# A change to a kernel

A Trainium2 kernel in raw Bass. Each change is traced through the code before it is run; then its result is given, and at the end why.

## The inputs

From the reference program:

~~~python
kernel_name = 'mk_cond_seq_d1_seqx_r4_af4df1'
~~~

The reference program's inputs, by name, type and shape:

~~~text
x: float32 [16, 256, 256]
cond_1024: float32 [16, 256]
L0_cond_ln_g: float32 [256]
L0_cond_ln_b: float32 [256]
L0_cond_Wg: float32 [256, 256]
L0_cond_bg: float32 [256]
L0_cond_Wb: float32 [256, 256]
L0_cond_bb: float32 [256]
L0_cond_Wqkv: float32 [768, 256]
L0_cond_bqkv: float32 [768]
L0_cond_Wp: float32 [256, 256]
L0_cond_bp: float32 [256]
L0_cond_W1: float32 [1024, 256]
L0_cond_b1: float32 [1024]
L0_cond_W2: float32 [256, 1024]
L0_cond_b2: float32 [256]
~~~

## The kernel

This version passes the check below.

~~~python
from contextlib import ExitStack
import concourse.bass as bass
from concourse import mybir
F32 = mybir.dt.float32
F32R = mybir.dt.float32r
F16 = mybir.dt.float16
BF16 = mybir.dt.bfloat16
ALU = mybir.AluOpType
ACT = mybir.ActivationFunctionType
AX = mybir.AxisListType
P = 128
B, N, D, H = 16, 256, 256, 16
HD = D // H
KT = D // P
TT = N // P
HH = H // 2
EPS = 1e-5
ROWS = 4 * HD + 2
VC = 2 * HD
LAG = 3
LEAD = 1
PR = 8
S_MT1, S_Q, S_K, S_MT0, S_AT, S_V, S_P, S_XT = 1, 2, 3, 7, 8, 8, 10, 13
WARM = 14
NSTK = 9
S_O1, S_O0 = 3, 11
def cond_block(nc, x, condT, vectors, WgT, WbT, WqkvT, WpT, bp, out):
    gb_dram = nc.dram_tensor("gb_rows", (B, 2 * D), F32, kind="Internal").ap()
    with ExitStack() as ctx:
        def sb(name, shape, dt=F32):
            return ctx.enter_context(nc.sbuf_tensor(name, shape, dt))
        def pb(name):
            return ctx.enter_context(nc.psum_tensor(name, [P, 512], F32))
        def sem(name):
            return ctx.enter_context(nc.semaphore(name))
        wqkv = sb("wqkv", [P, KT, 3 * D])
        wqkv_h = sb("wqkv_h", [P, KT, 3 * D], F32R)
        wqkv_l = sb("wqkv_l", [P, KT, 3 * D], F32R)
        wp = sb("wp", [P, KT, D])
        wp_h = sb("wp_h", [P, KT, D], F32R)
        wp_l = sb("wp_l", [P, KT, D], F32R)
        wg = sb("wg", [P, KT, D])
        wb = sb("wb", [P, KT, D])
        cond = sb("cond", [P, KT, B])
        vrows = sb("vrows", [7 * KT, P])
        vecs = sb("vecs", [P, 7, KT])
        row = sb("row", [1, 3 * D])
        row_l = sb("row_l", [1, 3 * D], F32R)
        rows = sb("rows", [P, 3 * D], F32R)
        ones_r = sb("ones_r", [P, N], F32R)
        ones = sb("ones", [P, P])
        ident = sb("ident", [P, P])
        zrows = sb("zrows", [2 * HH, N])
        zeros = sb("zeros", [P, 512], BF16)
        bv16 = sb("bv16", [P, KT])
        gT = sb("gT", [P, KT, B])
        bT = sb("bT", [P, KT, B])
        gfull = sb("gfull", [P, KT, B])
        bfull = sb("bfull", [P, KT, B])
        gbrow = sb("gbrow", [B, 2 * D])
        xa = sb("xa", [P, 2, TT, D])
        stats = sb("stats", [P, TT, 6])
        mv = sb("mv", [P, TT, 2])
        pause = sb("pause", [P, 1])
        vare = sb("vare", [P, 2, TT])
        rstd = sb("rstd", [P, 2, TT])
        minus_half = sb("minus_half", [P, 2, TT])
        xn = sb("xn", [P, TT, D])
        gcol = sb("gcol", [P, KT])
        bcol = sb("bcol", [P, KT])
        hT = sb("hT", [P, KT, N])
        hT_h = sb("hT_h", [P, 2, KT, N], F32R)
        hT_l = sb("hT_l", [P, 2, KT, N], F32R)
        qk_h = sb("qk_h", [P, 2, 2, 2, N], F32R)
        qk_l = sb("qk_l", [P, 2, 2, 2, N], F32R)
        qst = sb("qst", [P, 2, H, N], F32R)
        kst = sb("kst", [P, 2, H, N], F32R)
        v_st = sb("v_st", [P, 2, TT, H, VC])
        mx = sb("mx", [P, 2, 2, P])
        m_h = sb("m_h", [HH * TT, 2, P], F32R)
        m_l = sb("m_l", [HH * TT, 2, P], F32R)
        p32 = sb("p32", [P, PR, KT * N])
        oT = sb("oT", [P, 2, 2 * N])
        rec = sb("rec", [P, 2, TT, HH, 1])
        att = sb("att", [P, TT, D])
        aT_h = sb("aT_h", [P, KT, N], F32R)
        aT_l = sb("aT_l", [P, KT, N], F32R)
        xd = sb("xd", [P, 2, TT, D])
        gb = sb("gb", [P, 2, 2 * D])
        h1 = sb("h1", [P, TT, D])
        stats2 = sb("stats2", [P, TT, 6])
        mv2 = sb("mv2", [P, TT, 2])
        h1b = sb("h1b", [P, TT, D])
        y = sb("y", [P, 2, TT, D])
        st_ps = [pb("st0"), pb("st1")]
        sa_ps = [pb("sa0"), pb("sa1")]
        pv_ps = [pb("pv0"), pb("pv1")]
        m0, m1 = pb("m0"), pb("m1")
        small_in = sem("small_in")
        wqkv_in = sem("wqkv_in")
        wp_in = sem("wp_in")
        x_in = [sem("x_in0"), sem("x_in1")]
        xd_in = [sem("xd_in0"), sem("xd_in1")]
        stack_in = [[sem(f"stack_in{g}{p}") for p in range(2)] for g in range(2)]
        max_in = [[sem(f"max_in{g}{p}") for p in range(2)] for g in range(2)]
        ones_in = sem("ones_in")
        qk_row_in = sem("qk_row_in")
        out_row_in = sem("out_row_in")
        y_out = [sem("y_out0"), sem("y_out1")]
        gb_out = sem("gb_out")
        ident_zero = sem("ident_zero")
        ident_ready = sem("ident_ready")
        zeros_ready = sem("zeros_ready")
        pad_k_zero = sem("pad_k_zero")
        pad_1_zero = sem("pad_1_zero")
        rows_zero = sem("rows_zero")
        mx_zero = sem("mx_zero")
        pad_v_zero = sem("pad_v_zero")
        wqkvh_ready = sem("wqkvh_ready")
        wph_ready = sem("wph_ready")
        wqkvl_ready = sem("wqkvl_ready")
        wpl_ready = sem("wpl_ready")
        vecT_done = sem("vecT_done")
        vecs_ready = sem("vecs_ready")
        bv16_ready = sem("bv16_ready")
        gammaT_done = sem("gammaT_done")
        gT_ready = sem("gT_ready")
        gfull_ready = sem("gfull_ready")
        gbrow_done = sem("gbrow_done")
        gbrow_ready = sem("gbrow_ready")
        brow_done = sem("brow_done")
        brow_ready = sem("brow_ready")
        rowh_ready = sem("rowh_ready")
        rowl_ready = sem("rowl_ready")
        consts_ready = sem("consts_ready")
        v_step = sem("v_step")
        rstd_ready = sem("rstd_ready")
        xn_ready = sem("xn_ready")
        xnT_done = sem("xnT_done")
        hT_ready = sem("hT_ready")
        hTh_ready = sem("hTh_ready")
        hTl_ready = sem("hTl_ready")
        gcol_ready = sem("gcol_ready")
        q_done = sem("q_done")
        k_done = sem("k_done")
        qh_ready = sem("qh_ready")
        kh_ready = sem("kh_ready")
        ql_ready = sem("ql_ready")
        kl_ready = sem("kl_ready")
        v_done = sem("v_done")
        v_ready = sem("v_ready")
        sa_done = sem("sa_done")
        max_done = sem("max_done")
        mT_done = sem("mT_done")
        mh_ready = sem("mh_ready")
        ml_ready = sem("ml_ready")
        st_done = sem("st_done")
        exp_done = sem("exp_done")
        pv_done = sem("pv_done")
        oT_ready = sem("oT_ready")
        o_done = sem("o_done")
        rec_ready = sem("rec_ready")
        att_ready = sem("att_ready")
        attT_done = sem("attT_done")
        aTh_ready = sem("aTh_ready")
        aTl_ready = sem("aTl_ready")
        proj_done = sem("proj_done")
        h1_ready = sem("h1_ready")
        ln2_step = sem("ln2_step")
        h1b_ready = sem("h1b_ready")
        y_ready = sem("y_ready")
        def wait(eng, s, value):
            if value > 0:
                eng.wait_ge(s, value)
        def raw(ap):
            return ap.bitcast(F32)
        def has(a):
            return 0 <= a < B
        def first(a):
            return a == 0
        def half(a):
            return a // 2
        def par(a):
            return a % 2
        def steps(body, first=-2, last=B + 1):
            for b in range(first, last):
                body(b)
        x_t = x.rearrange("b (p t) d -> b p t d", p=P)
        out_t = out.rearrange("b (p t) d -> b p t d", p=P)
        block = ctx.enter_context(nc.Block())
        @block.sync
        def _(sp):
            sp.dma_start(xa[:, 0], x_t[0]).then_inc(x_in[0], 16)
            for dst, src in [
                (vrows[:], vectors),
                (cond[:], condT.rearrange("(k p) n -> p k n", p=P)),
                (wg[:], WgT.rearrange("(k p) n -> p k n", p=P)),
                (wb[:], WbT.rearrange("(k p) n -> p k n", p=P)),
                (row[:, 0:2 * D], vectors[4 * KT:6 * KT, :].rearrange("(a r) n -> a (r n)", a=1)),
                (row[:, 2 * D:3 * D], bp.rearrange("(a n) -> a n", a=1)),
            ]:
                sp.dma_start(dst, src).then_inc(small_in, 16)
            sp.dma_start(wqkv[:], WqkvT.rearrange("(k p) n -> p k n", p=P)).then_inc(wqkv_in, 16)
            sp.dma_start(xa[:, 1], x_t[1]).then_inc(x_in[1], 16)
            sp.dma_start(wp[:], WpT.rearrange("(k p) n -> p k n", p=P)).then_inc(wp_in, 16)
            sp.wait_ge(rowl_ready, 1)
            sp.dma_start(raw(rows[1:2, 0:2 * D]), raw(row_l[:, 0:2 * D])).then_inc(qk_row_in, 16)
            sp.wait_ge(consts_ready, 4)
            sp.wait_ge(pad_k_zero, 1)
            sp.wait_ge(pad_1_zero, 2)
            sp.dma_start(raw(kst[4 * HD:ROWS]).rearrange("r p h n -> r (p h n)"), ones[:]).then_inc(ones_in, 16)
            sp.wait_ge(gbrow_ready, 1)
            sp.dma_start(gb_dram, gbrow[:]).then_inc(gb_out, 16)
            sp.wait_ge(rowl_ready, 2)
            sp.dma_start(raw(rows[1:2, 2 * D:3 * D]), raw(row_l[:, 2 * D:3 * D])).then_inc(out_row_in, 16)
            sp.wait_ge(gb_out, 16)
            def stack(a, g, t):
                if not has(a):
                    return
                if first(a):
                    sp.wait_ge(pad_v_zero, 1)
                wait(sp, st_done, 16 * (a - 2) + HH * (g + 1))
                wait(sp, (ql_ready, kl_ready)[t], 1 * a + 1)
                s, p = stack_in[g][par(a)], par(a)
                dst, hi, lo = (qst, kst)[t], qk_h[:, p, t, g, :], qk_l[:, p, t, g, :]
                for r, src in enumerate((hi, lo, hi, lo) if t == 0 else (hi, hi, lo, lo)):
                    sp.dma_start(raw(dst[r * HD:(r + 1) * HD, p, g * HH:(g + 1) * HH, :]),
                                 raw(src)).then_inc(s, 16)
                if t == 0:
                    sp.dma_start(raw(qst[4 * HD:ROWS, p, g * HH:(g + 1) * HH, :]), zrows[:]).then_inc(s, 16)
            def maxima(a, g):
                if not has(a):
                    return
                wait(sp, ml_ready, 2 * a + g + 1)
                p = par(a)
                for r, m in ((0, m_h), (1, m_l)):
                    sp.dma_start(raw(qst[4 * HD + r:4 * HD + r + 1, p, g * HH:(g + 1) * HH, :])
                                 .rearrange("a h (t n) -> a (h t) n", t=TT),
                                 raw(m[:, g, :])).then_inc(max_in[g][p], 16)
            def step(b):
                stack(b + 1, 1, 0)
                stack(b + 1, 1, 1)
                maxima(b, 1)
                if has(b + 4):
                    wait(sp, xn_ready, 1 * (b + 2) + 1)
                    sp.dma_start(xa[:, par(b + 4)], x_t[b + 4]).then_inc(x_in[par(b + 4)], 16)
                stack(b + 2, 0, 0)
                maxima(b + 1, 0)
                stack(b + 2, 0, 1)
                if has(b):
                    wait(sp, y_ready, 1 * (b - 2) + 1)
                    sp.dma_start(xd[:, par(b)], x_t[b]).then_inc(xd_in[par(b)], 16)
                    sp.dma_start(gb[:, par(b)], gb_dram[b].rearrange("(a n) -> a n", a=1)
                                 .broadcast_to([P, 2 * D])).then_inc(xd_in[par(b)], 16)
                if has(b - 2):
                    wait(sp, y_ready, 1 * (b - 2) + 1)
                    sp.dma_start(out_t[b - 2], y[:, par(b - 2)]).then_inc(y_out[par(b - 2)], 16)
            steps(step, last=B + 2)
            for p in range(2):
                sp.wait_ge(y_out[p], 16 * (B // 2))
        @block.gpsimd
        def _(pool):
            pool.memset(ident[:], 0.0).then_inc(ident_zero, 1)
            pool.wait_ge(ident_zero, 1)
            pool.affine_select(out=ident[:], in_=ident[:], compare_op=ALU.not_equal, fill=1.0, base=0,
                               pattern=[[-1, P]], channel_multiplier=1).then_inc(ident_ready, 1)
            def step(b):
                for h in range(H):
                    if h == 4:
                        one, two = has(b + 3), has(b - 2)
                        if one:
                            wait(pool, v_step, 3 * (b + 3) + 3)
                            wait(pool, xn_ready, 1 * (b + 3))
                        if two:
                            wait(pool, ln2_step, 4 * (b - 2) + 3)
                            wait(pool, y_ready, 1 * (b - 2))
                        which = slice(0 if one else 1, 2 if two else 1)
                        pool.tensor_tensor(rstd[:, which], vare[:, which], minus_half[:, which],
                                           ALU.pow).then_inc(rstd_ready, 1)
                    if h == 1 and has(b - 2):
                        wait(pool, h1_ready, 1 * (b - 2) + 1)
                        wait(pool, y_ready, 1 * (b - 3) + 1)
                        pool.tensor_tensor(h1b[:], h1[:],
                                           gb[:, par(b - 2), D:2 * D].rearrange("p (a n) -> p a n", a=1)
                                           .broadcast_to([P, TT, D]), ALU.add).then_inc(h1b_ready, 1)
            pool.memset(raw(kst[:, 0]), 0.0).then_inc(pad_k_zero, 1)
            pool.memset(raw(rows[:]), 0.0).then_inc(rows_zero, 1)
            pool.memset(mx[:].rearrange("p a g c -> p (a g c)"), 0.0).then_inc(mx_zero, 1)
            step(-3)
            steps(step, last=B + 2)
        @block.scalar
        def _(act):
            def high_h(a, k):
                if not has(a):
                    return
                wait(act, xnT_done, 1 * a + 1)
                wait(act, v_done, 1 * (a - 2) + 1)
                nc.scalar.activation(hT_h[:, par(a), k, :], m0[:, k * N:(k + 1) * N], ACT.Identity,
                                     bias=bcol[:, k:k + 1], scale=gcol[:, k:k + 1]).then_inc(hTh_ready, 1)
            def high_max(a, g, ps):
                wait(act, mT_done, 2 * a + g + 1)
                wait(act, max_in[g][1 - par(a)], 32 * half(a - 1) + 32)
                nc.scalar.activation(m_h[:, g, :], ps[0:HH * TT, 0:P], ACT.Copy, scale=-1.0).then_inc(mh_ready, 1)
            def evict_out(a, g):
                if not has(a):
                    return
                wait(act, pv_done, 4 * a + 2 * g + 2)
                wait(act, o_done, 2 * (a - 1) + g + 1)
                nc.scalar.activation(oT[:, g, :], pv_ps[g][:], ACT.Copy).then_inc(oT_ready, 1)
            def step(b):
                for h in range(H):
                    if h == S_O1:
                        evict_out(b - 1, 1)
                    if h == S_O0:
                        evict_out(b, 0)
                    if h == S_Q + 4 and has(b + 2):
                        a = b + 2
                        wait(act, q_done, 1 * a + 1)
                        wait(act, stack_in[1][par(a)], 16 * NSTK * half(a))
                        wait(act, stack_in[0][par(a)], 16 * NSTK * half(a))
                        nc.scalar.activation(qk_h[:, par(a), 0].rearrange("p g n -> p (g n)"), m0[:],
                                             ACT.Copy).then_inc(qh_ready, 1)
                    if h == S_K + 4 and has(b + 2):
                        a = b + 2
                        wait(act, k_done, 1 * a + 1)
                        nc.scalar.activation(qk_h[:, par(a), 1].rearrange("p g n -> p (g n)"), m1[:],
                                             ACT.Copy).then_inc(kh_ready, 1)
                    if h == S_AT + 1 and has(b - 1):
                        wait(act, attT_done, 1 * (b - 1) + 1)
                        wait(act, proj_done, 1 * (b - 2) + 1)
                        nc.scalar.activation(aT_h[:].rearrange("p k n -> p (k n)"), m1[:],
                                             ACT.Copy).then_inc(aTh_ready, 1)
                    if h == S_V + 4 and has(b + 1):
                        a = b + 1
                        wait(act, v_done, 1 * a + 1)
                        wait(act, pv_done, 4 * (a - 1))
                        nc.scalar.activation(v_st[:, par(a), :, :, 0:HD],
                                             m0[:].rearrange("p (t h d) -> p t h d", t=TT, h=H),
                                             ACT.Copy).then_inc(v_ready, 1)
                    if h == S_MT1 + 1 and has(b):
                        high_max(b, 1, m1)
                    if h == S_MT0 + 1 and has(b + 1):
                        high_max(b + 1, 0, m0)
                    if h == S_XT + 1 and has(b + 3):
                        a = b + 3
                        wait(act, xnT_done, 1 * a + 1)
                        wait(act, gcol_ready, 1 * a + 1)
                        wait(act, hTl_ready, 1 * a)
                        for k in range(KT):
                            o = nc.scalar.activation(hT[:, k, :], m0[:, k * N:(k + 1) * N], ACT.Identity,
                                                     bias=bcol[:, k:k + 1], scale=gcol[:, k:k + 1])
                        o.then_inc(hT_ready, 1)
                    if h == 15:
                        high_h(b + 3, 0)
                        high_h(b + 3, 1)
                    if has(b):
                        i = 16 * b + h
                        wait(act, st_done, i + 1)
                        if h % 4 == 0:
                            wait(act, pv_done, 4 * b + h // 4 + 1 - PR // 4)
                        nc.scalar.activation(p32[:, h % PR, :], st_ps[h % 2][:], ACT.Exp).then_inc(exp_done, 1)
            act.wait_ge(consts_ready, 1)
            for pad in (kst, qst):
                nc.scalar.activation(pad[:, 1].rearrange("p h n -> p (h n)"),
                                     ones[:, 0:1].broadcast_to([P, H * N]), ACT.Copy, scale=0.0).then_inc(pad_1_zero, 1)
            act.wait_ge(wqkv_in, 16)
            nc.scalar.activation(wqkv_h[:], wqkv[:], ACT.Copy).then_inc(wqkvh_ready, 1)
            step(-3)
            act.wait_ge(wp_in, 16)
            nc.scalar.activation(wp_h[:], wp[:], ACT.Copy).then_inc(wph_ready, 1)
            steps(step)
        @block.vector
        def _(dve):
            def maximum(a, h):
                if not has(a):
                    return
                wait(dve, sa_done, 16 * a + h + 1)
                wait(dve, mT_done, 2 * (a - 2) + h // HH + 1)
                if first(a) and h == 0:
                    dve.wait_ge(mx_zero, 1)
                dve.tensor_reduce(mx[:, par(a), h // HH, (h % HH) * TT:(h % HH + 1) * TT],
                                  sa_ps[h % 2][:].rearrange("p (t n) -> p t n", t=TT),
                                  AX.X, ALU.max).then_inc(max_done, 1)
            def low_max(a, g):
                if not has(a):
                    return
                wait(dve, mh_ready, 2 * a + g + 1)
                dve.scalar_tensor_tensor(out=m_l[:, g, :], in0=(m0 if g == 0 else m1)[0:HH * TT, 0:P], scalar=-1.0,
                                         in1=m_h[:, g, :], op0=ALU.mult, op1=ALU.subtract).then_inc(ml_ready, 1)
            def normalise(a, g, stage):
                if not has(a):
                    return
                sums = pv_ps[g][:].rearrange("p (t h d) -> p t h d", t=TT, h=HH)
                if stage == 0:
                    wait(dve, o_done, 2 * a + g + 1)
                    dve.reciprocal(rec[:, g], sums[:, :, :, HD:HD + 1]).then_inc(rec_ready, 1)
                if stage == 1:
                    wait(dve, rec_ready, 2 * a + g + 1)
                    wait(dve, attT_done, 1 * (a - 1) + 1)
                    dve.tensor_tensor(att[:, :, g * P:(g + 1) * P].rearrange("p t (h d) -> p t h d", h=HH),
                                      sums[:, :, :, 0:HD], rec[:, g].broadcast_to([P, TT, HH, HD]),
                                      ALU.mult).then_inc(att_ready, 1)
            def low_qk(a, t, ps, hi_ready, lo_ready):
                if not has(a):
                    return
                wait(dve, hi_ready, 1 * a + 1)
                if t == 0:
                    wait(dve, stack_in[1][par(a)], 16 * NSTK * half(a))
                    wait(dve, stack_in[0][par(a)], 16 * NSTK * half(a))
                dve.tensor_tensor(qk_l[:, par(a), t].rearrange("p g n -> p (g n)"), ps[:],
                                  qk_h[:, par(a), t].rearrange("p g n -> p (g n)"),
                                  ALU.subtract).then_inc(lo_ready, 1)
            def norm1(a, stage):
                if not has(a):
                    return
                if stage == 0:
                    wait(dve, x_in[par(a)], 16 * (half(a) + 1))
                    for t in range(TT):
                        o = dve.bn_stats(stats[:, t, :], xa[:, par(a), t, :])
                    o.then_inc(v_step, 1)
                if stage == 1:
                    wait(dve, v_step, 3 * a + 1)
                    dve.memset(pause[:], 0.0)
                    for t in range(TT):
                        o = dve.bn_aggr(mv[:, t, :], stats[:, t, :])
                    o.then_inc(v_step, 1)
                if stage == 2:
                    wait(dve, v_step, 3 * a + 2)
                    dve.tensor_scalar(vare[:, 0], mv[:, :, 1], EPS, None, ALU.add).then_inc(v_step, 1)
                if stage == 3:
                    wait(dve, rstd_ready, 1 * a + 1)
                    wait(dve, xnT_done, 1 * a)
                    for t in range(TT):
                        o = dve.tensor_scalar(xn[:, t, :], xa[:, par(a), t, :], mv[:, t, 0:1], rstd[:, 0, t:t + 1],
                                              ALU.subtract, ALU.mult)
                    o.then_inc(xn_ready, 1)
                if stage == 4:
                    wait(dve, hTh_ready, 2 * a)
                    dve.tensor_copy(gcol[:], gfull[:, :, a])
                    dve.tensor_copy(bcol[:], bfull[:, :, a]).then_inc(gcol_ready, 1)
            def low_h(a, in_set_up=False):
                if not has(a) or first(a) != in_set_up:
                    return
                wait(dve, hTh_ready, 2 * a + 2)
                dve.tensor_tensor(hT_l[:, par(a)], hT[:], hT_h[:, par(a)], ALU.subtract).then_inc(hTl_ready, 1)
            def low_att(a):
                if not has(a):
                    return
                wait(dve, aTh_ready, 1 * a + 1)
                dve.tensor_tensor(aT_l[:].rearrange("p k n -> p (k n)"), m1[:],
                                  aT_h[:].rearrange("p k n -> p (k n)"), ALU.subtract).then_inc(aTl_ready, 1)
            def residual(a, stage):
                if not has(a):
                    return
                if stage == 0:
                    wait(dve, proj_done, 1 * a + 1)
                    wait(dve, xd_in[par(a)], 32 * (half(a) + 1))
                    wait(dve, h1b_ready, 1 * a)
                    dve.tensor_tensor(h1[:].rearrange("p t n -> p (t n)"), m1[:],
                                      xd[:, par(a)].rearrange("p t n -> p (t n)"), ALU.add).then_inc(h1_ready, 1)
                if stage == 1:
                    wait(dve, h1_ready, 1 * a + 1)
                    for t in range(TT):
                        o = dve.bn_stats(stats2[:, t, :], h1[:, t, :])
                    o.then_inc(ln2_step, 1)
                if stage == 2:
                    wait(dve, ln2_step, 4 * a + 1)
                    dve.memset(pause[:], 0.0)
                    for t in range(TT):
                        o = dve.bn_aggr(mv2[:, t, :], stats2[:, t, :])
                    o.then_inc(ln2_step, 1)
                if stage == 3:
                    wait(dve, ln2_step, 4 * a + 2)
                    dve.tensor_scalar(vare[:, 1], mv2[:, :, 1], EPS, None, ALU.add).then_inc(ln2_step, 1)
                if stage == 4:
                    wait(dve, y_out[par(a)], 16 * half(a))
                    for t in range(TT):
                        o = dve.scalar_tensor_tensor(out=y[:, par(a), t, :], in0=h1[:, t, :], scalar=mv2[:, t, 0:1],
                                                     in1=gb[:, par(a), 0:D], op0=ALU.subtract, op1=ALU.mult)
                    o.then_inc(ln2_step, 1)
                if stage == 5:
                    wait(dve, ln2_step, 4 * a + 4)
                    wait(dve, rstd_ready, 1 * a + 6)
                    wait(dve, h1b_ready, 1 * a + 1)
                    for t in range(TT):
                        o = dve.scalar_tensor_tensor(out=y[:, par(a), t, :], in0=y[:, par(a), t, :],
                                                     scalar=rstd[:, 1, t:t + 1], in1=h1b[:, t, :],
                                                     op0=ALU.mult, op1=ALU.add)
                    o.then_inc(y_ready, 1)
            def step(b):
                between = {
                    (0, 0): [lambda: residual(b - 2, 2)],
                    (0, 1): [lambda: low_h(b + 2), lambda: residual(b - 2, 3)],
                    (2, 0): [lambda: norm1(b + 3, 0), lambda: low_max(b, 1)],
                    (2, 1): [lambda: norm1(b + 3, 1)],
                    (4, 0): [lambda: residual(b - 2, 4), lambda: norm1(b + 3, 2)],
                    (5, 0): [lambda: normalise(b - 1, 1, 0)],
                    (5, 1): [lambda: normalise(b - 1, 1, 1)],
                    (6, 1): [lambda: low_qk(b + 2, 0, m0, qh_ready, ql_ready)],
                    (7, 1): [lambda: low_qk(b + 2, 1, m1, kh_ready, kl_ready)],
                    (8, 1): [lambda: low_max(b + 1, 0), lambda: residual(b - 2, 5)],
                    (9, 1): [lambda: low_att(b - 1)],
                    (11, 0): [lambda: norm1(b + 3, 3)],
                    (11, 1): [lambda: norm1(b + 3, 4)],
                    (13, 0): [lambda: normalise(b, 0, 0)],
                    (13, 1): [lambda: normalise(b, 0, 1)],
                    (14, 1): [lambda: residual(b - 1, 0)],
                    (15, 0): [lambda: residual(b - 1, 1)],
                }
                for h in range(H):
                    for part in between.get((h, 0), []):
                        part()
                    i = h + LEAD
                    maximum(b + 1 + i // H, i % H)
                    for part in between.get((h, 1), []):
                        part()
            dve.memset(ones[:], 1.0).then_inc(consts_ready, 1)
            dve.memset(minus_half[:], -0.5).then_inc(consts_ready, 1)
            dve.memset(raw(ones_r[:]), 1.0).then_inc(consts_ready, 1)
            dve.memset(zrows[:], 0.0).then_inc(consts_ready, 1)
            dve.memset(v_st[:, :, :, :, HD:VC].rearrange("p a t h d -> p (a t h) d"), D ** 0.5).then_inc(consts_ready, 1)
            dve.memset(raw(qst[:, 0]), 0.0).then_inc(pad_v_zero, 1)
            dve.memset(zeros[:], 0.0).then_inc(zeros_ready, 1)
            for stage in range(3):
                norm1(0, stage)
            dve.wait_ge(small_in, 16 * 6)
            dve.wait_ge(rows_zero, 1)
            dve.tensor_copy(rows[0:1, 0:2 * D], row[:, 0:2 * D]).then_inc(rowh_ready, 1)
            norm1(0, 3)
            dve.wait_ge(rowh_ready, 1)
            dve.tensor_tensor(row_l[:, 0:2 * D], row[:, 0:2 * D], rows[0:1, 0:2 * D],
                              ALU.subtract).then_inc(rowl_ready, 1)
            dve.wait_ge(vecT_done, 1)
            dve.tensor_copy(vecs[:].rearrange("p v k -> p (v k)"), pv_ps[0][:, 0:7 * KT]).then_inc(vecs_ready, 1)
            dve.wait_ge(vecs_ready, 1)
            dve.tensor_scalar(bv16[:], vecs[:, 6, :], D ** -0.5, None, ALU.mult).then_inc(bv16_ready, 1)
            dve.wait_ge(gammaT_done, 1)
            for k in range(KT):
                dve.tensor_scalar(gT[:, k, :], pv_ps[1][:, 16 * k:16 * k + B], vecs[:, 2, k:k + 1], None, ALU.add)
                o = dve.tensor_scalar(bT[:, k, :], pv_ps[1][:, 32 + 16 * k:32 + 16 * k + B], vecs[:, 3, k:k + 1],
                                      None, ALU.add)
            o.then_inc(gT_ready, 1)
            dve.wait_ge(gT_ready, 1)
            for k in range(KT):
                dve.tensor_scalar(gfull[:, k, :], gT[:, k, :], vecs[:, 0, k:k + 1], None, ALU.mult)
                o = dve.scalar_tensor_tensor(out=bfull[:, k, :], in0=gT[:, k, :], scalar=vecs[:, 1, k:k + 1],
                                             in1=bT[:, k, :], op0=ALU.mult, op1=ALU.add)
            o.then_inc(gfull_ready, 1)
            dve.wait_ge(gfull_ready, 1)
            norm1(0, 4)
            dve.wait_ge(wqkvh_ready, 1)
            dve.tensor_tensor(wqkv_l[:], wqkv[:], wqkv_h[:], ALU.subtract).then_inc(wqkvl_ready, 1)
            low_h(0, in_set_up=True)
            dve.wait_ge(gbrow_done, 1)
            dve.tensor_copy(gbrow[:], st_ps[0][0:B, :]).then_inc(gbrow_ready, 1)
            dve.wait_ge(wph_ready, 1)
            dve.tensor_tensor(wp_l[:], wp[:], wp_h[:], ALU.subtract).then_inc(wpl_ready, 1)
            out_bias = slice(2 * D, 3 * D)
            dve.wait_ge(brow_done, 1)
            dve.tensor_copy(row[:, out_bias], st_ps[1][0:1, 0:D]).then_inc(brow_ready, 1)
            dve.wait_ge(brow_ready, 1)
            dve.tensor_copy(rows[0:1, out_bias], row[:, out_bias]).then_inc(rowh_ready, 1)
            dve.wait_ge(rowh_ready, 2)
            dve.tensor_tensor(row_l[:, out_bias], row[:, out_bias], rows[0:1, out_bias],
                              ALU.subtract).then_inc(rowl_ready, 1)
            steps(step, last=B + 2)
        @block.tensor
        def _(pe):
            def mm(o, l, r, start, stop):
                return nc.tensor.matmul(o, l, r, start=start, stop=stop)
            def parts(o, l_h, l_l, r_h, r_l, k, bias=None):
                if bias and k == 0:
                    mm(o, *bias, True, False)
                for n, (l, r) in enumerate(((l_h, r_h), (l_l, r_h), (l_h, r_l))):
                    last = mm(o, l, r, not bias and k == 0 and n == 0, k == KT - 1 and n == 2)
                return last
            def project_qk(a, t, ps, done, quarter):
                p, g, k = par(a), quarter // KT, quarter % KT
                c = t * D + g * P
                o = parts(ps[:, g * N:(g + 1) * N], wqkv_h[:, k, c:c + P], wqkv_l[:, k, c:c + P],
                          hT_h[:, p, k, :], hT_l[:, p, k, :], k, (rows[:, c:c + P], ones_r[:]))
                if quarter == 3:
                    o.then_inc(done, 1)
            def project_v(a, quarter):
                p, t, k = par(a), quarter // KT, quarter % KT
                o = parts(m0[:, t * D:(t + 1) * D], hT_h[:, p, k, t * P:(t + 1) * P],
                          hT_l[:, p, k, t * P:(t + 1) * P], wqkv_h[:, k, 2 * D:3 * D],
                          wqkv_l[:, k, 2 * D:3 * D], k)
                if quarter == 3:
                    o.then_inc(v_done, 1)
            def project_out(quarter):
                t, k = quarter // KT, quarter % KT
                o = parts(m1[:, t * D:(t + 1) * D], aT_h[:, k, t * P:(t + 1) * P],
                          aT_l[:, k, t * P:(t + 1) * P], wp_h[:, k, :], wp_l[:, k, :], k,
                          (ones_r[:, 0:P], rows[:, 2 * D:3 * D]))
                if quarter == 3:
                    o.then_inc(proj_done, 1)
            def scores_max(a, h):
                if not has(a):
                    return
                p = par(a)
                if first(a) and h == 0:
                    pe.wait_ge(ones_in, 16)
                    pe.wait_ge(pad_k_zero, 1)
                    pe.wait_ge(pad_1_zero, 2)
                    pe.wait_ge(pad_v_zero, 1)
                if h % HH == 0:
                    wait(pe, stack_in[h // HH][p], 16 * NSTK * (half(a) + 1))
                wait(pe, max_done, 16 * a + h - 1)
                for t in range(TT):
                    o = mm(sa_ps[h % 2][:, t * N:(t + 1) * N], qst[:, p, h, t * P:(t + 1) * P],
                           kst[:, p, h, :], True, True)
                o.then_inc(sa_done, 1)
            def scores(b, h):
                p = par(b)
                if first(b) and h < 2:
                    pe.wait_ge(brow_ready, 1)
                if h % HH == 0:
                    wait(pe, max_in[h // HH][p], 32 * (half(b) + 1))
                wait(pe, exp_done, 16 * b + h - 1)
                for t in range(TT):
                    o = mm(st_ps[h % 2][:, t * N:(t + 1) * N], kst[:, p, h, t * P:(t + 1) * P],
                           qst[:, p, h, :], True, True)
                o.then_inc(st_done, 1)
            def weigh(b, q):
                p, g, c = par(b), q // 2, q % 2 * N
                wait(pe, exp_done, 16 * b + 4 * q + 4)
                if q == 0:
                    wait(pe, v_ready, 1 * b + 1)
                if q % 2 == 0:
                    wait(pe, att_ready, 2 * b + g - 1)
                for k in range(TT):
                    for j in range(4):
                        h = 4 * q + j
                        o = mm(pv_ps[g][32 * j:32 * j + VC, c:c + N], v_st[:, p, k, h, :],
                               p32[:, h % PR, k * N:(k + 1) * N], k == 0, k == TT - 1)
                o.then_inc(pv_done, 1)
            def out_by_token(a, g):
                if not has(a):
                    return
                wait(pe, oT_ready, 2 * a + g + 1)
                for t in range(TT):
                    for c in range(2):
                        o = nc.tensor.transpose(pv_ps[g][:, t * N + c * P:t * N + (c + 1) * P],
                                                oT[:, g, c * N + t * P:c * N + (t + 1) * P], ident[:])
                o.then_inc(o_done, 1)
            def warm_up(n):
                for _ in range(n):
                    mm(sa_ps[1][:], zeros[:, 0:P], zeros[:], True, True)
            def transpose_max(a, g, ps):
                if not has(a):
                    return
                wait(pe, max_done, 16 * a + HH * (g + 1))
                nc.tensor.transpose(ps[:, 0:P], mx[:, par(a), g, :], ident[:]).then_inc(mT_done, 1)
            def step(b):
                for h in range(H):
                    if h == H - LEAD and first(b + 2):
                        pe.wait_ge(zeros_ready, 1)
                        warm_up(WARM)
                    if has(b):
                        scores(b, h)
                    i = h + LEAD
                    scores_max(b + 1 + i // H, i % H)
                    a, j = (b, h - LAG) if h >= LAG else (b - 1, h - LAG + H)
                    if has(a) and j % 4 == 3:
                        weigh(a, j // 4)
                    if h == S_O1 + 1:
                        out_by_token(b - 1, 1)
                    if h == S_O0 + 1:
                        out_by_token(b, 0)
                    if h == S_MT1 and has(b):
                        if has(b - 2):
                            wait(pe, h1_ready, 1 * (b - 2) + 1)
                        else:
                            wait(pe, kl_ready, b + 2)
                        transpose_max(b, 1, m1)
                    if S_Q <= h < S_Q + 4 and has(b + 2):
                        if h == S_Q:
                            wait(pe, hTl_ready, 1 * (b + 2) + 1)
                        project_qk(b + 2, 0, m0, q_done, h - S_Q)
                    if S_K <= h < S_K + 4 and has(b + 2):
                        if h == S_K:
                            wait(pe, ml_ready, 2 * b + 2)
                        project_qk(b + 2, 1, m1, k_done, h - S_K)
                    if h == S_MT0 and has(b + 1):
                        wait(pe, ql_ready, (1 * (b + 2) + 1) if has(b + 2) else B)
                        transpose_max(b + 1, 0, m0)
                    if h == S_AT and has(b - 1):
                        wait(pe, att_ready, 2 * (b - 1) + 2)
                        wait(pe, kl_ready, (1 * (b + 2) + 1) if has(b + 2) else B)
                        for t in range(TT):
                            for k in range(KT):
                                o = nc.tensor.transpose(m1[:, k * N + t * P:k * N + (t + 1) * P],
                                                        att[:, t, k * P:(k + 1) * P], ident[:])
                        o.then_inc(attT_done, 1)
                    if S_V <= h < S_V + 4 and has(b + 1):
                        if h == S_V:
                            wait(pe, ml_ready, 2 * (b + 1) + 1)
                            wait(pe, hTl_ready, 1 * (b + 1) + 1)
                        project_v(b + 1, h - S_V)
                    if S_P <= h < S_P + 4 and has(b - 1):
                        if h == S_P and first(b - 1):
                            pe.wait_ge(out_row_in, 16)
                            pe.wait_ge(wpl_ready, 1)
                        if h == S_P:
                            wait(pe, aTl_ready, 1 * (b - 1) + 1)
                        project_out(h - S_P)
                    if h == S_XT and has(b + 3):
                        wait(pe, xn_ready, 1 * (b + 3) + 1)
                        wait(pe, v_ready, 1 * (b + 1) + 1)
                        for t in range(TT):
                            for k in range(KT):
                                o = nc.tensor.transpose(m0[:, k * N + t * P:k * N + (t + 1) * P],
                                                        xn[:, t, k * P:(k + 1) * P], ident[:])
                        o.then_inc(xnT_done, 1)
            pe.wait_ge(small_in, 16 * 6)
            pe.wait_ge(ident_ready, 1)
            nc.tensor.transpose(pv_ps[0][:, 0:7 * KT], vrows[:], ident[0:7 * KT, 0:7 * KT]).then_inc(vecT_done, 1)
            for w, c in ((wg, 0), (wb, 32)):
                for m in range(KT):
                    for k in range(KT):
                        o = mm(pv_ps[1][:, c + 16 * m:c + 16 * m + B], w[:, k, m * P:(m + 1) * P], cond[:, k, :],
                               k == 0, k == KT - 1)
            o.then_inc(gammaT_done, 1)
            step(-3)
            pe.wait_ge(gfull_ready, 1)
            for i, w in enumerate((gfull, bfull)):
                for k in range(KT):
                    o = nc.tensor.transpose(st_ps[0][0:B, (2 * i + k) * P:(2 * i + k + 1) * P], w[:, k, :],
                                            ident[:])
            o.then_inc(gbrow_done, 1)
            pe.wait_ge(wp_in, 16)
            pe.wait_ge(bv16_ready, 1)
            for k in range(KT):
                mm(st_ps[1][0:1, 0:D], bv16[:, k:k + 1], wp[:, k, :], k == 0, False)
            mm(st_ps[1][0:1, 0:D], ones[0:1, 0:1], row[:, 2 * D:3 * D], False, True).then_inc(brow_done, 1)
            pe.wait_ge(wqkvl_ready, 1)
            pe.wait_ge(qk_row_in, 16)
            pe.wait_ge(consts_ready, 5)
            steps(step)
def kernel(**inputs):
    import concourse.bacc as bacc
    import numpy as np
    from concourse.bass_utils import run_bass_kernel_spmd
    nc = bacc.Bacc("TRN2", target_bir_lowering=False, num_devices=1)
    get = lambda name: np.asarray(inputs["L0_cond_" + name])
    def by_kind(w):
        w = w.reshape((H, HD, 3) + w.shape[1:])
        qk = np.moveaxis(w[:, :, :2].reshape((2, HH, HD, 2) + w.shape[3:]), 3, 0)
        return np.concatenate([np.swapaxes(qk, 2, 3).reshape((2 * D,) + w.shape[3:]),
                               w[:, :, 2].reshape((D,) + w.shape[3:])])
    arrays = {
        "x": np.asarray(inputs["x"]),
        "condT": np.asarray(inputs["cond_1024"]).T,
        "vectors": np.concatenate([get("ln_g"), get("ln_b"), get("bg"), get("bb"),
                                   by_kind(get("bqkv"))]).reshape(7 * KT, P),
        "WgT": get("Wg").T,
        "WbT": get("Wb").T,
        "WqkvT": by_kind(get("Wqkv")).T,
        "WpT": get("Wp").T, "bp": get("bp"),
    }
    arrays = {name + "_dram": np.ascontiguousarray(a) for name, a in arrays.items()}
    args = [nc.dram_tensor(name, a.shape, mybir.dt.from_np(a.dtype), kind="ExternalInput").ap()
            for name, a in arrays.items()]
    args.append(nc.dram_tensor("out_dram", (B, N, D), F32, kind="ExternalOutput").ap())
    cond_block(nc, *args)
    result = run_bass_kernel_spmd(nc, [arrays], core_ids=[0])
    return result.results[0]["out_dram"]
~~~

## The check

Each version is built for the chip and then run in the instruction-level simulator with its race detector on. The run must end, and the outputs must be finite and agree with the reference within bounds. A version can fail by a data race, a semaphore race, a deadlock, NaN or inf, wrong values, a read of memory that it has not written, or a refusal by the build. The simulator fills memory that was never written with NaN and refuses most reads of bytes that still belong to an earlier tile.

## Change 1, to the kernel above

~~~diff
--- before.py
+++ after.py
@@ -169,6 +169,7 @@
         ln2_step = sem("ln2_step")
         h1b_ready = sem("h1b_ready")
         y_ready = sem("y_ready")
+        y_step = sem("y_step")
         def wait(eng, s, value):
             if value > 0:
                 eng.wait_ge(s, value)
@@ -264,19 +265,51 @@
             pool.wait_ge(ident_zero, 1)
             pool.affine_select(out=ident[:], in_=ident[:], compare_op=ALU.not_equal, fill=1.0, base=0,
                                pattern=[[-1, P]], channel_multiplier=1).then_inc(ident_ready, 1)
+            def norm_x(a):
+                wait(pool, rstd_ready, 1 * a + 1)
+                wait(pool, xnT_done, 1 * a)
+                for t in range(TT):
+                    o = pool.tensor_scalar(xn[:, t, :], xa[:, par(a), t, :], mv[:, t, 0:1], rstd[:, 0, t:t + 1],
+                                           ALU.subtract, ALU.mult)
+                o.then_inc(xn_ready, 1)
+            def norm_y(a):
+                rows_y = lambda c: gb[:, par(a), c * D:(c + 1) * D].rearrange("p (a n) -> p a n", a=1) \
+                    .broadcast_to([P, TT, D])
+                wait(pool, rstd_ready, 1 * a + 6)
+                wait(pool, y_out[par(a)], 16 * half(a))
+                for t in range(TT):
+                    o = pool.tensor_scalar(y[:, par(a), t, :], h1[:, t, :], mv2[:, t, 0:1], rstd[:, 1, t:t + 1],
+                                           ALU.subtract, ALU.mult)
+                o.then_inc(y_step, 1)
+                wait(pool, y_step, 2 * a + 1)
+                pool.tensor_tensor(y[:, par(a)], y[:, par(a)], rows_y(0), ALU.mult).then_inc(y_step, 1)
+                wait(pool, y_step, 2 * a + 2)
+                wait(pool, h1b_ready, 1 * a + 1)
+                pool.tensor_tensor(y[:, par(a)], y[:, par(a)], h1b[:], ALU.add).then_inc(y_ready, 1)
+            def low_h(a):
+                if not has(a):
+                    return
+                wait(pool, hTh_ready, 2 * a + 2)
+                pool.tensor_tensor(hT_l[:, par(a)], hT[:], hT_h[:, par(a)], ALU.subtract).then_inc(hTl_ready, 1)
             def step(b):
                 for h in range(H):
+                    if h == 0:
+                        low_h(b + 2)
                     if h == 4:
                         one, two = has(b + 3), has(b - 2)
                         if one:
                             wait(pool, v_step, 3 * (b + 3) + 3)
                             wait(pool, xn_ready, 1 * (b + 3))
                         if two:
-                            wait(pool, ln2_step, 4 * (b - 2) + 3)
+                            wait(pool, ln2_step, 3 * (b - 2) + 3)
                             wait(pool, y_ready, 1 * (b - 2))
                         which = slice(0 if one else 1, 2 if two else 1)
                         pool.tensor_tensor(rstd[:, which], vare[:, which], minus_half[:, which],
                                            ALU.pow).then_inc(rstd_ready, 1)
+                    if h == 5 and has(b + 3) and not first(b + 3):
+                        norm_x(b + 3)
+                    if h == 6 and has(b - 2):
+                        norm_y(b - 2)
                     if h == 1 and has(b - 2):
                         wait(pool, h1_ready, 1 * (b - 2) + 1)
                         wait(pool, y_ready, 1 * (b - 3) + 1)
@@ -438,11 +471,6 @@
                     wait(dve, hTh_ready, 2 * a)
                     dve.tensor_copy(gcol[:], gfull[:, :, a])
                     dve.tensor_copy(bcol[:], bfull[:, :, a]).then_inc(gcol_ready, 1)
-            def low_h(a, in_set_up=False):
-                if not has(a) or first(a) != in_set_up:
-                    return
-                wait(dve, hTh_ready, 2 * a + 2)
-                dve.tensor_tensor(hT_l[:, par(a)], hT[:], hT_h[:, par(a)], ALU.subtract).then_inc(hTl_ready, 1)
             def low_att(a):
                 if not has(a):
                     return
@@ -455,7 +483,7 @@
                 if stage == 0:
                     wait(dve, proj_done, 1 * a + 1)
                     wait(dve, xd_in[par(a)], 32 * (half(a) + 1))
-                    wait(dve, h1b_ready, 1 * a)
+                    wait(dve, y_ready, 1 * a)
                     dve.tensor_tensor(h1[:].rearrange("p t n -> p (t n)"), m1[:],
                                       xd[:, par(a)].rearrange("p t n -> p (t n)"), ALU.add).then_inc(h1_ready, 1)
                 if stage == 1:
@@ -464,43 +492,27 @@
                         o = dve.bn_stats(stats2[:, t, :], h1[:, t, :])
                     o.then_inc(ln2_step, 1)
                 if stage == 2:
-                    wait(dve, ln2_step, 4 * a + 1)
+                    wait(dve, ln2_step, 3 * a + 1)
                     dve.memset(pause[:], 0.0)
                     for t in range(TT):
                         o = dve.bn_aggr(mv2[:, t, :], stats2[:, t, :])
                     o.then_inc(ln2_step, 1)
                 if stage == 3:
-                    wait(dve, ln2_step, 4 * a + 2)
+                    wait(dve, ln2_step, 3 * a + 2)
                     dve.tensor_scalar(vare[:, 1], mv2[:, :, 1], EPS, None, ALU.add).then_inc(ln2_step, 1)
-                if stage == 4:
-                    wait(dve, y_out[par(a)], 16 * half(a))
-                    for t in range(TT):
-                        o = dve.scalar_tensor_tensor(out=y[:, par(a), t, :], in0=h1[:, t, :], scalar=mv2[:, t, 0:1],
-                                                     in1=gb[:, par(a), 0:D], op0=ALU.subtract, op1=ALU.mult)
-                    o.then_inc(ln2_step, 1)
-                if stage == 5:
-                    wait(dve, ln2_step, 4 * a + 4)
-                    wait(dve, rstd_ready, 1 * a + 6)
-                    wait(dve, h1b_ready, 1 * a + 1)
-                    for t in range(TT):
-                        o = dve.scalar_tensor_tensor(out=y[:, par(a), t, :], in0=y[:, par(a), t, :],
-                                                     scalar=rstd[:, 1, t:t + 1], in1=h1b[:, t, :],
-                                                     op0=ALU.mult, op1=ALU.add)
-                    o.then_inc(y_ready, 1)
             def step(b):
                 between = {
                     (0, 0): [lambda: residual(b - 2, 2)],
-                    (0, 1): [lambda: low_h(b + 2), lambda: residual(b - 2, 3)],
+                    (0, 1): [lambda: residual(b - 2, 3)],
                     (2, 0): [lambda: norm1(b + 3, 0), lambda: low_max(b, 1)],
                     (2, 1): [lambda: norm1(b + 3, 1)],
-                    (4, 0): [lambda: residual(b - 2, 4), lambda: norm1(b + 3, 2)],
+                    (4, 0): [lambda: norm1(b + 3, 2)],
                     (5, 0): [lambda: normalise(b - 1, 1, 0)],
                     (5, 1): [lambda: normalise(b - 1, 1, 1)],
                     (6, 1): [lambda: low_qk(b + 2, 0, m0, qh_ready, ql_ready)],
                     (7, 1): [lambda: low_qk(b + 2, 1, m1, kh_ready, kl_ready)],
-                    (8, 1): [lambda: low_max(b + 1, 0), lambda: residual(b - 2, 5)],
+                    (8, 1): [lambda: low_max(b + 1, 0)],
                     (9, 1): [lambda: low_att(b - 1)],
-                    (11, 0): [lambda: norm1(b + 3, 3)],
                     (11, 1): [lambda: norm1(b + 3, 4)],
                     (13, 0): [lambda: normalise(b, 0, 0)],
                     (13, 1): [lambda: normalise(b, 0, 1)],
@@ -550,7 +562,6 @@
             norm1(0, 4)
             dve.wait_ge(wqkvh_ready, 1)
             dve.tensor_tensor(wqkv_l[:], wqkv[:], wqkv_h[:], ALU.subtract).then_inc(wqkvl_ready, 1)
-            low_h(0, in_set_up=True)
             dve.wait_ge(gbrow_done, 1)
             dve.tensor_copy(gbrow[:], st_ps[0][0:B, :]).then_inc(gbrow_ready, 1)
             dve.wait_ge(wph_ready, 1)
~~~

### Trace

1. The hunks, in order.
 - New semaphore `y_step`.
 - Pool gains `norm_x` (xa, mv, rstd slot 0 into xn, inc `xn_ready`), `norm_y` (h1, mv2, rstd slot 1, gb, h1b into y, inc `y_step` and `y_ready`) and `low_h` (hT, hT_h into hT_l, inc `hTl_ready`). They sit at h = 5, 6 and 0.
 - The pow's wait becomes `3 * (b - 2) + 3`.
 - DVE loses `low_h`, residual stages 4 and 5, and `norm1` stage 3 in the loop.
 - Residual stage 0 now waits `y_ready` a in place of `h1b_ready` a. `ln2_step` counts 3 per a.

2. Counts. `ln2_step` is raised by stages 1, 2 and 3, so after item a it reads 3a+3. Stage 2 waits 3a+1, stage 3 waits 3a+2 and Pool waits 3a+3; for a = 0: 1, 2, 3; for a = 15: 46, 47, 48. `y_step` rises twice per item, with waits 2a+1 and 2a+2. `rstd_ready` rises once per step from b = -3 to 17, 21 in all; norm_y(15) waits 15+6 = 21, raised in step 17. norm_x(1) waits 2, raised in step -2. All agree.

3. Are all items covered? DVE set-up still calls `norm1(0, 3)`, and Pool skips `first(b + 3)`. Pool's norm_x covers a = 1..15 at b = -2..12. norm_y covers a = 0..15 at b = 2..17, and `steps(step, last=B + 2)` reaches 17. low_h covers a = 0 at b = -2 through a = 15 at b = 13.

4. `xn_ready` now has two incrementing engines. Can they mix? DVE raises it once, for a = 0. In step -2 Pool passes `wait(pool, xn_ready, 1 * (b + 3))` with value 1 before norm_x(1), so DVE's increment precedes Pool's first. `y_ready` and `hTl_ready` come from Pool alone.

5. Operands of norm_x(a). xa and mv: Pool waited `v_step` 3a+3 at h = 4, after DVE's bn_stats (which waited `x_in`) and bn_aggr. rstd: the explicit `wait(pool, rstd_ready, 1 * a + 1)` follows the pow. xn's old reader is closed by `xnT_done` a. Sync reloads xa only after `xn_ready`, now raised by the actual reader.

6. The removed DVE stage 3 took its `rstd_ready` wait with it. What stops DVE's `norm1(a+1, 1)` from overwriting mv while Pool reads it for a? That stage waits only on `v_step`, DVE's own. Other DVE waits must serve. With b = a-3, PE waits `xn_ready` a+1 at h = 13 of step b, and at h = 15 of step b issues `scores_max(b+2, 0)`, which raises `sa_done`. DVE's `maximum(b+2, 0)` at h = 15 of step b waits for that value, before mv is written at (2, 1) of step b+1.
 - First: a = 1, b = -2: `maximum(0, 0)` waits `sa_done` 1, and PE reaches it after `xn_ready` 2.
 - Middle: a = 8, b = 5: `maximum(7, 0)` waits 113.
 - Last overwrite: a+1 = 15, b = 11: `maximum(13, 0)`, present.
 For a = 0 the reader is DVE itself. The Trainium skill's TensorE page says matmuls start and complete in program order, so the chain holds.

7. The same chain serves `vare[:, 0]`: DVE rewrites it at (4, 0) of step b+1, and `xn_ready` a+1 comes after Pool waited for its own pow. For a = 0 the kept set-up stage waits `rstd_ready` 1. Rewriting rstd slot 0 is held by `xn_ready` at h = 4.

8. Second layer norm: with stage 5 and its waits gone, do mv2, `vare[:, 1]` and h1 have a guard? Residual(a+1, 0) at (14, 1) of step a+2 waits `y_ready` a+1, raised by the last instruction of norm_y(a). That instruction follows two `y_step` waits and an `rstd_ready` wait, so every read of h1, mv2 and rstd for a, and the pow, is finished. Stages 1 to 3 for a+1 come later on DVE. The new `y_ready` wait is exactly what replaces the old order. `h1b_ready` is covered too, since norm_y waits for it.

9. Buffers of norm_y. gb arrived with `xd_in` 32*(half+1), which DVE waited before h1; Pool waited `h1_ready` at h = 1. The next gb load waits `y_ready`. y's earlier output DMA is closed by `wait(pool, y_out[par(a)], 16 * half(a))`: a = 2 waits 16, the store of item 0. Rewriting y in place is separated by `y_step` waits, which the skill's GPSIMD page asks for only where a different core's partitions are read; here the cores also keep their own partitions.

10. low_h on Pool. `hTh_ready` 2a+2 follows ACT's hT and hT_h writes on its FIFO queue. The old PE reads of hT_l at this parity: `high_h` waited `v_done` a-1, meaning project_v(a-2) is complete, and the earlier project_qk matmuls with it. ACT rewrites hT after `hTl_ready`. gcol's rewrite has its own `hTh_ready` 2a wait in stage 4, so the lost DVE wait is not missed.

11. Cycles? Pool at step b, h = 0 needs ACT's step b-1, h = 15. That needs PE's xnT(b+2) at step b-1, h = 13, which needs norm_x(b+2) in Pool's step b-1: earlier in Pool's order. norm_x(b+3) needs `xnT_done` b+3, the same transpose. norm_y(b-2) needs `v_step` and `ln2_step` from DVE up to (4, 0) of step b, plus the store issued by sync in step b-2, which needs norm_y(b-4). DVE's new wait sits at (14, 1) of step b, after all those. The xd load in sync's step b waits norm_y(b-2), after the stacks for b+2 group 0 and `maxima(b, 1)` have been issued. No loop.

12. Start-up: Pool low_h(0) waits `hTh_ready` 2, from ACT's step(-3), which needs `gcol_ready` 1 and `xnT_done` 1. PE's step(-3) and DVE's set-up give those without Pool beyond the first pow and the rows memset. PE then waits `hTl_ready` 1 at S_Q of step -2. It proceeds.

13. Legality. All new Pool operands are in SBUF; no PSUM is touched. Tensor scalars are [P, 1] fp32, both of one dtype. The broadcast of gb has the form already used in the h1b add. The F32R output of a Pool `tensor_tensor` is new; the Trainium skill does not say that it is barred. Values: (h1-mean)·rstd·gamma + h1b equals the old product in another order, with only rounding differences.

14. Weighing: no unguarded access, count mismatch or cycle was found. The riskiest new access is Pool's read of mv against DVE's next bn_aggr, closed by PE's `wait(pe, xn_ready, 1 * (b + 3) + 1)` followed by `wait(dve, sa_done, 16 * a + h + 1)`. The remaining doubt is the builder's view of the new Pool operands. The forecast is a pass.

Verdict before the run: it passes the check (chance of passing: 86 in 100).

### Result

The version failed with a data race.

~~~text
PsumBankConflict: PSUM bank conflict (core 0): PE WRITE(m0) and the earlier Activation READ(m0) both use PSUM bank 6, partitions 0-31, and nothing orders them: the earlier instruction is Activation instruction #9 and engine PE is only synchronized with Activation instructions through #8.
Prior Instruction I-1081 : ACT Activation wait:S[q_done]>=1 out=[dt.float32r@qk_h_set:[[2048, 128], [1, 512]]] in=[dt.float32@m0_set:[[512, 128], [1, 512]], 0, 1, 0] func=ActivationFunctionType.Copy  update:S[qh_ready]++1
Current Instruction I-3776 :  PE Matmult wait:S[xn_ready]>=2 out=[dt.float32@m0_set:[[512, 128], [1, 128]]] in=[dt.float32@ident_set:[[128, 128], [1, 128]], dt.float32@xn_set:[[512, 128], [1, 128]]] start_tensor_calc=True stop_tensor_calc=True is_transpose=True tile_size=(128, 128) tile_position=(0, 0) 
~~~

## Trying a fix

The PE write waits `xn_ready` >= 2, so it is the transpose for item 1 at `S_XT` of step -2. The read, Activation #9, waits `q_done` >= 1: it copies item 0's q from `m0` and raises `qh_ready`. Before the change DVE raised `xn_ready` at (11, 0), after `low_qk` at (6, 1) had waited for `qh_ready`. Removing `norm1(b + 3, 3)` there and calling `norm_x` on Pool cut that path. From step -1 the `ql_ready` wait at `S_MT0` covers it, but `has(b + 1)` is false in step -2, and there `v_ready` is waited at 0. DVE's read of `m0` in `low_qk` is open too. PE must therefore wait for `ql_ready` of item b+2, which covers both reads. `m1` needs nothing: `kl_ready` reaches PE through `stack_in` before step -1.

~~~diff
--- before.py
+++ after.py
@@ -719,4 +719,5 @@
                     if h == S_XT and has(b + 3):
                         wait(pe, xn_ready, 1 * (b + 3) + 1)
+                        wait(pe, ql_ready, 1 * (b + 2) + 1)
                         wait(pe, v_ready, 1 * (b + 1) + 1)
                         for t in range(TT):
~~~

The added wait has value b+3: nothing in step -3, 1 in step -2, and 15 in step 12, the last with a transpose. `ql_ready` 1 follows ACT's read and DVE's own read of `m0`. DVE raises it at (6, 1) without needing the later transpose, so no cycle appears. From step -1 the same value was already waited at `S_MT0`. The remaining risk is another order that DVE's removed work carried, or a refusal of Pool's new operands behind this fault. Chance of passing: 85 in 100.

The patched version passed the check.

The run confirms that waiting for `ql_ready` b+3 before the transpose orders both reads of `m0`, and no second fault shows; the patched version was not run on a chip. The patch cures the fault. Only step -2 needs it: from step -1 PE has already waited for that value at `S_MT0`, so the wait adds no order there. It gives up nothing of the change.

## Why change 1 failed

The deciding rule, from the message and the PSUM page, is that two engines on one bank and quadrant must be ordered. After the change Pool's order reaches back only to DVE's `v_step` 6 at (4, 0), and so through `wph_ready` to ACT's eighth instruction, the message's "#8".

A chip lacks the order too. That page says overlap raises an error and spoils reads; an early transpose would also destroy q. Whether timing hits it there was not run.

The trace in hindsight. Step 6 began rightly with "The removed DVE stage 3 took its `rstd_ready` wait with it", but followed only mv. Step 4 checked that `xn_ready` counts do not mix, and never asked what else a value from DVE had told PE. No step visited `m0` at S_XT; step 14's "no unguarded access" therefore did not follow, and its riskiest access was the wrong one.

It was assumed that a semaphore with the same count keeps its meaning when another engine raises it. Reading the table in DVE's `step` upward from the removed (11, 0), and evaluating PE's S_XT waits at b = -2, would have shown the gap.

The counts in step 2 and the mv chain in step 6 recount correctly. Step 12's list of what start-up needs from Pool was short: PE also waits `ident_ready`, which Pool raises before the rows memset and the first pow, so start-up still proceeds. The trace named no second fault, and the patched version showed none.

To carry over. When an increment moves to another engine, list every earlier wait and access that the old engine's order carried to its waiters, and check what each waiter then reuses, a PSUM bank or any other buffer, on every trip, above all where other waits come to 0 or are skipped.
